# A change to a kernel

A Trainium2 kernel in raw Bass. Each change is traced through the code before it is run; then its result is given, and at the end why.

## The inputs

From the reference program:

~~~python
kernel_name = 'mk_conv_seq_d1_conv_nchw16_fcec8b'
_drawn_inputs = setup_inputs
def setup_inputs(seed: int = 0):
    np.random.seed(seed)
    _w = jnp.asarray
    def _rec_inputs():
        import jax
        import jax.numpy as jnp
        _gk = jax.random.key(seed)
        x = -0.003879 + 1.002 * jax.random.normal(jax.random.fold_in(_gk, 1), (1, 16, 88, 88), jnp.float32)
        return x
    x = _rec_inputs()
    def _L0_conv_setup():
        import jax, jax.numpy as jnp
        import numpy as np
        NMEM, NSEQ, C, WF, HF = (30, 16, 256, 22, 22)
        WL, HL = (88, 88)
        ALPHA = 20.0
        def _bilinear(x, size):
            return jax.image.resize(x, x.shape[:-2] + tuple(size), method='bilinear', antialias=False)
        key = jax.random.key(seed)
        k1, k2, k3, k4 = jax.random.split(key, 4)
        return {'test_scores': jax.random.normal(k1, (1, NSEQ, WL, HL), jnp.float32), 'train_labels': jax.random.uniform(k2, (NMEM, NSEQ, WL, HL), jnp.float32), 'test_feat': jax.random.normal(k3, (1, NSEQ, C, WF, HF), jnp.float32), 'train_feats': jax.random.normal(k4, (NMEM, NSEQ, C, WF, HF), jnp.float32), 'softmax_temp': jnp.full((1,), 50.0, jnp.float32)}
    _L0_conv_all = _L0_conv_setup()
    _L0_conv_in = {k: v for k, v in _L0_conv_all.items() if k in ('train_labels', 'test_feat', 'train_feats', 'softmax_temp', )}
    del _L0_conv_all
    return {
        "x": x,
        "L0_conv_train_labels": _L0_conv_in["train_labels"],
        "L0_conv_test_feat": _L0_conv_in["test_feat"],
        "L0_conv_train_feats": _L0_conv_in["train_feats"],
        "L0_conv_softmax_temp": _L0_conv_in["softmax_temp"],
    }
def setup_inputs(seed=0):
    import zlib
    import numpy as np
    out = dict(_drawn_inputs(seed))
    spreads = {}
    factors = {'L0_conv_train_labels': 6.938, 'L0_conv_test_feat': 6.713, 'L0_conv_train_feats': 6.945}
    for name, (base, spread) in spreads.items():
        noise = np.random.default_rng([zlib.crc32(name.encode()), seed]).standard_normal(out[name].shape)
        drawn = base * np.exp(spread * noise) if base else spread * noise
        out[name] = jnp.asarray(drawn.astype(out[name].dtype))
    for name, factor in factors.items():
        out[name] = (out[name] * factor).astype(out[name].dtype)
    return out
~~~

## The kernel

This version passes the check below.

~~~python
from contextlib import ExitStack
import concourse.bass as bass
from concourse import mybir
ALU = mybir.AluOpType
ACT = mybir.ActivationFunctionType
AX = mybir.AxisListType
F32 = mybir.dt.float32
F32R = mybir.dt.float32r
BF16 = mybir.dt.bfloat16
I32 = mybir.dt.int32
P = 128
NMEM, NSEQ, C, WF, HF = 30, 16, 256, 22, 22
WL, HL = 88, 88
PIX = WF * HF
CC = C // P
JT = 4
JP = PIX // JT
U = 6
BODIES = NMEM // U
PAIRS = NMEM * NSEQ
TWO = 2 * NMEM
SLOT = NMEM + 1
NCOL = NSEQ * SLOT
RAW = 20
SUM = 10
RK = 4
LAB = 4
TSC = 3
PART = 3
BANKS = 6
SQUARE = 16
SCALE = 3
ROUND = 2
SPREAD = 4
LABELS = 2
FIN = 5
STEPS = 3
RSQ = 2 + 3 * STEPS
MAGIC = 0x5F3759DF
LIMIT = 64.0
ALPHA = 20.0
GX = HF + 1
UPS = 4
ROUND_DONE = 64
MAPS_DONE = 160
MIX = 9
def upsampling():
    import numpy as np
    up = np.zeros((5, WF, 3, WL), np.float32)
    for o in range(WL):
        at = (o + 0.5) * WF / WL - 0.5
        lo = int(np.floor(at))
        f = at - lo
        y0, y1 = max(lo, 0), min(lo + 1, WF - 1)
        if y0 == y1:
            up[0, y0, 0, o], up[1, y0, 1, o], up[0, y0, 2, o] = 1.0, 2.0, 1.0
        else:
            up[0, y0, 0, o], up[0, y1, 0, o], up[2, y0, 0, o] = (1 - f) ** 2, f * f, 2 * f * (1 - f)
            up[1, y0, 1, o], up[1, y1, 1, o] = 2 * (1 - f) ** 2, 2 * f * f
            up[3, y0, 1, o] = up[4, y0, 1, o] = 2 * f * (1 - f)
            up[0, y0, 2, o], up[0, y1, 2, o] = 1 - f, f
    return up.reshape(5 * WF, 3 * WL)
def along():
    import numpy as np
    w = np.zeros((5, GX, UPS), np.float32)
    for x in range(GX):
        for k in range(UPS):
            h = (k + 0.5) / UPS
            h = 1.0 if x == 0 else 0.0 if x == GX - 1 else h
            w[:, x, k] = ((1 - h) ** 2 / (NMEM - 1), h * h / (NMEM - 1), h * (1 - h) / (NMEM - 1), 1 - h, h)
    return w.reshape(1, 5 * GX * UPS)
def build(nc, x, labels, test_feat, train_feats, temp, c_up, c_along, out):
    with ExitStack() as ctx:
        def sb(name, shape, dt=F32):
            return ctx.enter_context(nc.sbuf_tensor(name, shape, dt))
        def sem(name):
            return ctx.enter_context(nc.semaphore(name))
        raw_all = sb("raw_all", [P, RAW, CC, PIX])
        raw = [raw_all[:, s] for s in range(RAW)]
        sq_all = sb("sq_all", [P, 2, CC, PIX])
        sq = [sq_all[:, s] for s in range(2)]
        sumsq = sb("sumsq", [P, SUM, PIX])
        rkb = [sb(f"rkb{s}", [P, PIX]) for s in range(RK)]
        tsc_all = sb("tsc_all", [P, TSC, CC, PIX])
        tsc = [tsc_all[:, s] for s in range(TSC)]
        hi_all = sb("hi_all", [P, PART * CC * PIX], F32R)
        lo_all = sb("lo_all", [P, PART * CC * PIX], F32R)
        hi, lo = ([part[:, s * CC * PIX:(s + 1) * CC * PIX].rearrange("p (c k) -> p c k", c=CC) for s in range(PART)]
                  for part in (hi_all, lo_all))
        te_both = sb("te_both", [P, 2, CC, PIX])
        te_raw, te_sc = te_both[:, 0], te_both[:, 1]
        te_ss = sb("te_ss", [P, PIX])
        te_rkb = sb("te_rkb", [P, PIX])
        te_hi = sb("te_hi", [P, 2 * CC * PIX], F32R)
        te_lo = sb("te_lo", [P, 2 * CC * PIX], F32R)
        first6 = sb("first6", [P, 32])
        first7 = sb("first7", [P, 32])
        hots = sb("hots", [P, 64])
        root_r = sb("root_r", [P, JP])
        rk_rows = sb("rk_rows", [P, JP])
        rkd = nc.dram_tensor("rkd", (2, 7, PIX), F32, kind="Internal").ap()
        lab_rows = sb("lab_rows", [60, PIX])
        lab_down = sb("lab_down", [60, PIX // 2])
        labb = [sb(f"labb{s}", [JP, PIX]) for s in range(LAB)]
        labd = nc.dram_tensor("labd", (2, NMEM, PIX), F32, kind="Internal").ap()
        junk = [sb(f"junk{t}", [JP, PIX], BF16) for t in range(JT)]
        den = sb("den", [JP, 2, JT * NMEM])
        num = sb("num", [JP, 2, JT * NMEM])
        rden = sb("rden", [JP, JT * NMEM])
        quot = sb("quot", [JP, JT, SLOT])
        dsum = sb("dsum", [JP, JT])
        tops = sb("tops", [JP, JT])
        lows = sb("lows", [JP, JT])
        tempc = sb("tempc", [P, 1])
        bias = sb("bias", [P, 1])
        hot = sb("hot", [1, 1], I32)
        GP = 5 * WF
        quotd = nc.dram_tensor("quotd", (2, PIX, SLOT), F32, kind="Internal").ap()
        one = sb("one", [GP, HF, SLOT])
        other = sb("other", [GP, HF, SLOT])
        prods = sb("prods", [GP, HF, NMEM])
        gram = sb("gram", [GP, HF])
        up = sb("up", [GP, 3, WL])
        ways = sb("ways", [WL, 5, GX * UPS])
        lines = sb("lines", [WL, 3, HF + 2])
        terms = sb("terms", [WL, 5, GX * UPS])
        both = sb("both", [WL, GX * UPS])
        spreads = sb("spreads", [WL, GX * UPS])
        means = sb("means", [WL, GX * UPS])
        ones = sb("ones", [WL, GX * UPS])
        inverse = sb("inverse", [WL, HL])
        certain = sb("certain", [WL, HL])
        xin = sb("xin", [WL, HL])
        blend = sb("blend", [WL, HL])
        psum = [ctx.enter_context(nc.psum_tensor(f"banks{h}", [P, 4, 512], F32)) for h in range(2)]
        s_bank = [psum[b // 4][0:JP, b % 4, 0:PIX] for b in range(BANKS)]
        n_bank = psum[1][:, 2]
        line_bank = psum[1][0:WL, 3, 0:3 * HF].rearrange("p (k x) -> p k x", k=3)
        te_bank = psum[1][:, 3, 0:PIX]
        n_sum, n_y, n_z = (n_bank[:, k * P:k * P + JP] for k in range(3))
        const_in, lab_in, te_in, x_in = sem("const_in"), sem("lab_in"), sem("te_in"), sem("x_in")
        tr_in = [sem(f"tr_in{s}") for s in range(RAW)]
        rk_out, labd_out, te_rkb_in, quot_out, maps_in = (sem(k) for k in ("rk_out", "labd_out", "te_rkb_in", "quot_out", "maps_in"))
        rkb_in = [sem(f"rkb_in{s}") for s in range(RK)]
        labb_in = [sem(f"labb_in{s}") for s in range(LAB)]
        inited = sem("inited")
        squared, added, normed, root, mulled, rounded, rest = (
            sem(k) for k in ("squared", "added", "normed", "root", "mulled", "rounded", "rest"))
        te_squared, te_added, te_heated, te_scaled, te_rounded, te_ready = (
            sem(k) for k in ("te_squared", "te_added", "te_heated", "te_scaled", "te_rounded", "te_ready"))
        scored, exped, summed = sem("scored"), sem("exped"), sem("summed")
        lab_sum, divided = sem("lab_sum"), sem("divided")
        hot_ready, maxed, lowered = sem("hot_ready"), sem("maxed"), sem("lowered")
        paired, summed_up, lined, evened, mixed, inverted, certified, blended = (
            sem(k) for k in ("paired", "summed_up", "lined", "evened", "mixed", "inverted", "certified", "blended"))
        out_done = sem("out_done")
        SCORED0, SUMMED0, DIVIDED0 = 2 * JT, BANKS, FIN
        tr_v = train_feats.rearrange("m n (p c) h w -> m n p c (h w)", c=CC)
        te_v = test_feat.rearrange("o n (p c) h w -> (o n) p c (h w)", c=CC)
        lab_v = labels.rearrange("m n (h y r) x -> n h m y r x", h=2, r=UPS)
        def lab_of(region):
            return region[0:60].rearrange("p (y r x) -> p y r x", y=WF // 2, r=2)
        lab_first = lab_of(raw_all[:, RAW - 2:RAW].rearrange("p u c k -> p (u c k)"))
        lab_later = lab_of(te_both[:, :, :, :].rearrange("p u c k -> p (u c k)"))
        def slots():
            for s in range(TWO):
                yield s, s // NMEM, s % NMEM // U, s % U
        def either(eng, sequences):
            eng.wait_ge(hot_ready, 1)
            is_hot = eng.value_load(hot[0:1, 0:1], min_val=0, max_val=1)
            with eng.If(is_hot == 0):
                sequences(guarded=False)
            with eng.Else():
                sequences(guarded=True)
        block = ctx.enter_context(nc.Block())
        @block.sync
        def _(sp):
            def load(s, m, n):
                sp.dma_start(raw[s % RAW], tr_v[m, n]).then_inc(tr_in[s % RAW], 16)
            def labels_of(region, n):
                for h in range(2):
                    sp.dma_start(region[30 * h:30 * h + NMEM], lab_v[n, h, :, :, 1:3, :]).then_inc(lab_in, 16)
            def keep_labels(n, par):
                sp.wait_ge(lab_sum, n * 2 + 2)
                for h in range(2):
                    sp.dma_start(labd[par, :, h * (PIX // 2):(h + 1) * (PIX // 2)],
                                 lab_down[30 * h:30 * h + NMEM, :]).then_inc(labd_out, 16)
            def keep_roots(b, par, n_rows):
                sp.wait_ge(root, b * RSQ + RSQ)
                for g in range(4):
                    sp.dma_start(rkd[par, 0:n_rows, g * JP:(g + 1) * JP], rk_rows[32 * g:32 * g + n_rows, :]).then_inc(rk_out, 16)
            def spread(s, b):
                sp.dma_start(rkb[s % RK][:, :], rkd[b % 2, s % U:s % U + 1, :].broadcast_to((P, PIX))).then_inc(rkb_in[s % RK], 16)
            def spread_test(b):
                sp.dma_start(te_rkb[:, :], rkd[b % 2, 6:7, :].broadcast_to((P, PIX))).then_inc(te_rkb_in, 16)
            def spread_labels(s, par):
                sp.dma_start(labb[s % LAB][:, :],
                             labd[par, s % NMEM:s % NMEM + 1, :].broadcast_to((JP, PIX))).then_inc(labb_in[s % LAB], 16)
            def keep_quotients(n, par):
                sp.wait_ge(divided, n * FIN + (DIVIDED0 + FIN))
                for t in range(JT):
                    sp.dma_start(quotd[par, t * JP:(t + 1) * JP, :], quot[:, t, :]).then_inc(quot_out, 16)
            def neighbours(par, kind):
                whole = quotd[par].rearrange("(y x) m -> y x m", y=WF)
                at = kind * WF
                if kind == 4:
                    sp.dma_start(one[at:at + WF, 0:HF - 1, :], whole[:, 1:HF, :]).then_inc(maps_in, 16)
                else:
                    sp.dma_start(one[at:at + WF, :, :], whole).then_inc(maps_in, 16)
                dx, dy = ((0, 0), (1, 0), (0, 1), (1, 1), (0, 1))[kind]
                sp.dma_start(other[at:at + WF - dy, 0:HF - dx, :], whole[dy:WF, dx:HF, :]).then_inc(maps_in, 16)
            def load_scores(n):
                sp.wait_ge(blended, n * 2 + 2)
                sp.dma_start(xin[:, :], x[0, (n + (NSEQ - 1)) % NSEQ]).then_inc(x_in, 16)
            def keep_result(n):
                sp.wait_ge(blended, n * 2 + 4)
                sp.dma_start(out[0, (n + (NSEQ - 1)) % NSEQ], blend[:, :]).then_inc(out_done, 16)
            for done, many in ((quot_out, ROUND_DONE), (maps_in, MAPS_DONE), (x_in, 16), (out_done, 16)):
                sp.sem_inc(done, many)
            sp.dma_start(tempc[:, :], temp.rearrange("(o t) -> o t", o=1).broadcast_to((P, 1))).then_inc(const_in, 16)
            sp.dma_start(te_raw, te_v[0]).then_inc(te_in, 16)
            sp.dma_start(up[:, :, :], c_up.rearrange("p (k y) -> p k y", k=3)).then_inc(const_in, 16)
            sp.dma_start(ways[:, :, :].rearrange("p k x -> p (k x)"), c_along.broadcast_to((WL, 5 * GX * UPS))).then_inc(const_in, 16)
            for q in range(U):
                load(q, q, 0)
            labels_of(lab_first, 0)
            for q in range(U, RAW - 2):
                load(q, q, 0)
            sp.wait_ge(lab_sum, 1)
            for q in range(RAW - 2, RAW):
                load(q, q, 0)
            keep_labels(0, 0)
            keep_roots(0, 0, 7)
            sp.wait_ge(labd_out, 32)
            for q in range(LABELS):
                spread_labels(q, 0)
            sp.wait_ge(rk_out, 64)
            spread_test(0)
            for q in range(SPREAD):
                spread(q, 0)
            with sp.Fori(0, NSEQ // 2) as n2:
                for s, par, i, u in slots():
                    q, n = n2 * TWO + s, n2 * 2 + par
                    b = s // U + 1
                    if u == 0:
                        sp.wait_ge(mulled, q + SCALE)
                        keep_roots(n2 * (TWO // U) + b, b % 2, 7 if i == 2 else U)
                    if u == U - SPREAD:
                        sp.wait_ge(rk_out, (n2 * (TWO // U) + b) * 64 + 64)
                        if i == 2:
                            spread_test(b)
                    sp.wait_ge(mulled, q + 1)
                    spread(s + SPREAD, (s + SPREAD) // U)
                    if (s + LABELS) % NMEM == 0:
                        sp.wait_ge(labd_out, n * 32 + 64)
                    sp.wait_ge(summed, q * JT + (SUMMED0 + JT * (LABELS - LAB + 1)))
                    spread_labels(s + LABELS, (s + LABELS) // NMEM % 2)
                    load(s + RAW, (s + RAW) % NMEM, (n2 * 2 + (s + RAW) // NMEM) % NSEQ)
                    if i == 0 and u == 1:
                        sp.wait_ge(te_ready, n + 1)
                        sp.dma_start(te_raw, te_v[(n + 1) % NSEQ]).then_inc(te_in, 16)
                    if i == 3 and u == 3:
                        sp.wait_ge(te_ready, n + 2)
                        labels_of(lab_later, (n + 1) % NSEQ)
                    if i == 4 and u == 2:
                        keep_labels(n + 1, 1 - par)
                    if i == 0 and u == 2:
                        keep_quotients(n, par)
                    if i == 0 and u == 4:
                        sp.wait_ge(quot_out, n * ROUND_DONE + 2 * ROUND_DONE)
                        sp.wait_ge(paired, n + 1)
                        sp.wait_ge(lined, n + 1)
                    if i == 0 and u >= 4 or i == 1 and u in (1, 3, 4):
                        neighbours(par, u - 4 if i == 0 else 2 + (1, 3, 4).index(u))
                    if i == 1 and u == 5:
                        load_scores(n)
                    if i == 4 and u == 1:
                        keep_result(n)
            load_scores(NSEQ)
            keep_quotients(NSEQ, 0)
            sp.wait_ge(quot_out, NSEQ * ROUND_DONE + 2 * ROUND_DONE)
            sp.wait_ge(paired, NSEQ + 1)
            sp.wait_ge(lined, NSEQ + 1)
            for kind in range(5):
                neighbours(0, kind)
            keep_result(NSEQ)
            for s in range(RAW):
                sp.wait_ge(tr_in[s], (PAIRS // RAW + 1) * 16)
            for q in range(PAIRS, PAIRS + SPREAD):
                sp.wait_ge(rkb_in[q % RK], (q // RK + 1) * 16)
            for q in range(PAIRS, PAIRS + LABELS):
                sp.wait_ge(labb_in[q % LAB], (q // LAB + 1) * 16)
            sp.wait_ge(out_done, (NSEQ + 2) * 16)
        @block.scalar
        def _(act):
            def square(q, s, loads):
                act.wait_ge(tr_in[s % RAW], loads * 16)
                if not isinstance(q, int) or q >= 2:
                    act.wait_ge(added, q - 1)
                act.activation(sq[s % 2], raw[s % RAW], ACT.Square).then_inc(squared, 1)
            def round_up(q, s):
                act.wait_ge(mulled, q + 1)
                if not isinstance(q, int) or q >= PART:
                    act.wait_ge(scored, q * JT + (SCORED0 - JT * (PART - 1)))
                act.copy(hi[s % PART], tsc[s % TSC]).then_inc(rounded, 1)
            def column(of, par, s, t):
                return of[:, par, t * NMEM + s % NMEM:t * NMEM + s % NMEM + 1]
            def exps(q, s, par, t, guarded):
                bank = s_bank[(s * JT + t) % BANKS]
                if guarded:
                    act.wait_ge(lowered, q * JT + (t + 1))
                    act.activation(bank, bank, ACT.Exp, bias=lows[:, t:t + 1], accum_out=column(den, par, s, t)).then_inc(exped, 1)
                else:
                    act.wait_ge(scored, q * JT + (SCORED0 + t + 1))
                    act.activation(bank, bank, ACT.Exp, accum_out=column(den, par, s, t)).then_inc(exped, 1)
            def square_test(n):
                act.wait_ge(te_in, n * 16 + 16)
                act.activation(te_sc, te_raw, ACT.Square).then_inc(te_squared, 1)
            def heat_test(n):
                act.wait_ge(evened, n + 1)
                act.wait_ge(te_rkb_in, n * 16 + 16)
                act.wait_ge(const_in, 48)
                act.activation(te_bank, te_rkb[:, :], ACT.Copy, scale=tempc[:, 0:1]).then_inc(te_heated, 1)
            def round_test(n, par):
                act.wait_ge(te_scaled, n * CC + CC)
                act.copy(te_hi[:, par * (CC * PIX):(par + 1) * (CC * PIX)], te_sc.rearrange("p c k -> p (c k)")).then_inc(te_rounded, 1)
            def even(n):
                act.wait_ge(lined, n + 2)
                act.wait_ge(mixed, n * MIX + MIX)
                act.copy(lines[:, :, 1:HF + 1], line_bank).then_inc(evened, 1)
            def certify(n):
                act.wait_ge(inverted, n + 2)
                act.wait_ge(blended, n * 2 + 2)
                act.activation(certain[:, :], inverse[:, :], ACT.Exp, scale=ALPHA, bias=bias[0:WL, 0:1]).then_inc(certified, 1)
            act.sem_inc(evened, 1)
            act.sem_inc(certified, 1)
            square_test(0)
            for q in range(SQUARE):
                square(q, q, 1)
            heat_test(0)
            round_test(0, 0)
            for q in range(ROUND):
                round_up(q, q)
            def sequences(guarded):
                with act.Fori(0, NSEQ // 2) as n2:
                    for s, par, i, u in slots():
                        q, n = n2 * TWO + s, n2 * 2 + par
                        if i == 0 and u == 0:
                            act.wait_ge(divided, n * FIN + DIVIDED0)
                        exps(q, s, par, 0, guarded)
                        square(q + SQUARE, s + SQUARE, n2 * (TWO // RAW) + ((s + SQUARE) // RAW + 1))
                        exps(q, s, par, 1, guarded)
                        exps(q, s, par, 2, guarded)
                        round_up(q + ROUND, s + ROUND)
                        exps(q, s, par, 3, guarded)
                        if i == 1 and u == 0:
                            square_test(n + 1)
                        if i == 2 and u == 3:
                            even(n)
                        if i == 2 and u == 4:
                            heat_test(n + 1)
                        if i == 2 and u == 5:
                            round_test(n + 1, 1 - par)
                        if i == 3 and u == 3:
                            certify(n)
            either(act, sequences)
            even(NSEQ)
            certify(NSEQ)
        @block.gpsimd
        def _(pool):
            pool.memset(first7[:, :], 1.0).then_inc(inited, 1)
            pool.memset(first6[:, :], 1.0).then_inc(inited, 1)
            pool.memset(hots[:, :], 0.0).then_inc(inited, 1)
            pool.memset(one[:, :, :], 0.0).then_inc(inited, 1)
            pool.memset(other[:, :, :], 0.0).then_inc(inited, 1)
            pool.memset(lines[:, :, :], 0.0).then_inc(inited, 1)
            pool.memset(ones[:, :], 1.0).then_inc(inited, 1)
            pool.wait_ge(inited, 3)
            pool.memset(first7[:, 1:7], 0.0).then_inc(inited, 1)
            pool.memset(first6[:, 1:6], 0.0).then_inc(inited, 1)
            pool.memset(hots[:, 31:32], 1.0).then_inc(inited, 1)
            pool.memset(bias[:, :], -ALPHA).then_inc(inited, 1)
            pool.memset(den[:, 1, :], 1.0).then_inc(inited, 1)
            pool.memset(num[:, 1, :], 1.0).then_inc(inited, 1)
            def add(q, s, bodies=0):
                pool.wait_ge(squared, q + 1)
                if s >= SUM:
                    pool.wait_ge(normed, bodies + ((s - SUM) // U + 1))
                pool.tensor_tensor(sumsq[:, s % SUM, :], sq[s % 2][:, 0, :], sq[s % 2][:, 1, :], ALU.add).then_inc(added, 1)
            def scale(q, s, loads):
                pool.wait_ge(rkb_in[s % RK], loads * 16)
                if not isinstance(q, int) or q >= TSC:
                    pool.wait_ge(rest, q - (TSC - 1))
                pool.tensor_tensor(tsc[s % TSC], raw[s % RAW], rkb[s % RK][:, :].rearrange("p (o k) -> p o k", o=1).broadcast_to((P, CC, PIX)),
                                  ALU.mult).then_inc(mulled, 1)
            def add_test(n):
                pool.wait_ge(te_squared, n + 1)
                pool.tensor_tensor(te_ss[:, :], te_sc[:, 0, :], te_sc[:, 1, :], ALU.add).then_inc(te_added, 1)
            def rest_test(n, par):
                pool.wait_ge(te_rounded, n + 1)
                at = slice(par * (CC * PIX), (par + 1) * (CC * PIX))
                pool.tensor_tensor(te_lo[:, at], te_sc.rearrange("p c k -> p (c k)"), te_hi[:, at].bitcast(F32),
                                   ALU.subtract).then_inc(te_ready, 1)
            def pair_up(n):
                pool.wait_ge(maps_in, n * MAPS_DONE + 2 * MAPS_DONE)
                pool.wait_ge(summed_up, n + 1)
                pool.tensor_tensor(prods[:, :, :], one[:, :, 0:NMEM], other[:, :, 0:NMEM], ALU.mult).then_inc(paired, 1)
            def phases(ap):
                return ap.rearrange("p (x k) -> p x k", k=UPS)
            def weigh(n, k):
                if k == 0:
                    pool.wait_ge(evened, n + 2)
                    pool.wait_ge(inverted, n + 1)
                    pool.wait_ge(blended, n * 2 + 2)
                line, x0 = ((0, 0), (0, 1), (1, 0), (2, 0), (2, 1))[k]
                seen = lines[:, line, x0:x0 + GX].rearrange("p (x o) -> p x o", o=1).broadcast_to((WL, GX, UPS))
                pool.tensor_tensor(phases(terms[:, k, :]), phases(ways[:, k, :]), seen, ALU.mult).then_inc(mixed, 1)
            def gather(n, k):
                done = n * MIX + MIX
                if k == 0:
                    pool.wait_ge(mixed, done + 2)
                    pool.tensor_tensor(both[:, :], terms[:, 0, :], terms[:, 1, :], ALU.add).then_inc(mixed, 1)
                elif k == 1:
                    pool.wait_ge(mixed, done + 6)
                    pool.tensor_tensor(spreads[:, :], both[:, :], terms[:, 2, :], ALU.add).then_inc(mixed, 1)
                    pool.wait_ge(mixed, done + 7)
                    pool.tensor_tensor(spreads[:, :], spreads[:, :], ones[:, :], ALU.add).then_inc(mixed, 1)
                else:
                    pool.wait_ge(mixed, done + 5)
                    pool.tensor_tensor(means[:, :], terms[:, 3, :], terms[:, 4, :], ALU.add).then_inc(mixed, 1)
            def finish(n):
                pool.wait_ge(certified, n + 2)
                pool.wait_ge(mixed, n * MIX + 2 * MIX)
                pool.tensor_tensor(certain[:, :], certain[:, :], means[:, 2:2 + HL], ALU.mult).then_inc(blended, 1)
                pool.wait_ge(blended, n * 2 + 3)
                pool.wait_ge(x_in, n * 16 + 32)
                pool.wait_ge(out_done, n * 16 + 16)
                pool.tensor_tensor(blend[:, :], certain[:, :], xin[:, :], ALU.add).then_inc(blended, 1)
            pool.wait_ge(inited, 13)
            pool.sem_inc(paired, 1)
            pool.sem_inc(mixed, MIX)
            pool.sem_inc(blended, 2)
            add_test(0)
            for q in range(SQUARE):
                add(q, q)
            for q in range(SCALE):
                scale(q, q, 1)
            rest_test(0, 0)
            with pool.Fori(0, NSEQ // 2) as n2:
                for s, par, i, u in slots():
                    q, n = n2 * TWO + s, n2 * 2 + par
                    add(q + SQUARE, s + SQUARE, n2 * (TWO // U))
                    scale(q + SCALE, s + SCALE, n2 * (TWO // RK) + ((s + SCALE) // RK + 1))
                    if i == 1 and u == 0:
                        add_test(n + 1)
                    if i == 2 and u == 0:
                        pair_up(n)
                    if i == 2 and u == 4:
                        weigh(n, 0)
                        weigh(n, 1)
                        weigh(n, 2)
                    if i == 2 and u == 5:
                        weigh(n, 3)
                        weigh(n, 4)
                        gather(n, 0)
                    if i == 3 and u == 0:
                        gather(n, 1)
                        gather(n, 2)
                    if i == 3 and u == 0:
                        rest_test(n + 1, 1 - par)
                    if i == 3 and u == 5:
                        finish(n)
            pair_up(NSEQ)
            for k in range(5):
                weigh(NSEQ, k)
            for k in range(3):
                gather(NSEQ, k)
            finish(NSEQ)
        @block.vector
        def _(dve):
            def inverse_root(b, step):
                done = b * RSQ + step
                bits = root_r[:, :].bitcast(I32)
                if step == 0:
                    dve.wait_ge(normed, b + 1)
                    dve.tensor_scalar(n_y.bitcast(I32), n_sum.bitcast(I32), 1, None, ALU.arith_shift_right).then_inc(root, 1)
                    return
                dve.wait_ge(root, done)
                if step == 1:
                    dve.tensor_scalar(bits, n_y.bitcast(I32), -1.0, float(MAGIC), ALU.mult, ALU.add).then_inc(root, 1)
                elif step % 3 == 2:
                    dve.tensor_tensor(n_y, n_sum, root_r[:, :], ALU.mult).then_inc(root, 1)
                elif step % 3 == 0:
                    dve.scalar_tensor_tensor(out=n_z, in0=n_y, scalar=-0.5, in1=root_r[:, :], op0=ALU.mult, op1=ALU.mult).then_inc(root, 1)
                else:
                    if step == RSQ - 1 and not (isinstance(b, int) and b == 0):
                        dve.wait_ge(rk_out, b * 64)
                    dve.scalar_tensor_tensor(out=rk_rows[:, :] if step == RSQ - 1 else root_r[:, :], in0=n_z, scalar=1.5, in1=root_r[:, :],
                                             op0=ALU.add, op1=ALU.mult).then_inc(root, 1)
            def take_rest(q, s):
                dve.wait_ge(rounded, q + 1)
                dve.tensor_tensor(lo[s % PART], tsc[s % TSC], hi[s % PART].bitcast(F32), ALU.subtract).then_inc(rest, 1)
            def scale_test(n, c):
                if c == 0:
                    dve.wait_ge(te_heated, n + 1)
                dve.tensor_tensor(te_sc[:, c, :], te_raw[:, c, :], te_bank, ALU.mult).then_inc(te_scaled, 1)
            def add_labels(region, n):
                dve.wait_ge(lab_in, n * 32 + 32)
                mid = region.rearrange("p y r (x q) -> p y r x q", q=UPS)
                half = lab_rows[:, :].rearrange("p (y x q) -> p y x q", x=HF, q=2)
                dve.tensor_tensor(half, mid[:, :, 0, :, 1:3], mid[:, :, 1, :, 1:3], ALU.add).then_inc(lab_sum, 1)
                dve.wait_ge(lab_sum, n * 2 + 1)
                if not isinstance(n, int):
                    dve.wait_ge(labd_out, n * 32)
                dve.tensor_tensor(lab_down[:, :].rearrange("p (y x) -> p y x", x=HF), half[:, :, :, 0], half[:, :, :, 1],
                                  ALU.add).then_inc(lab_sum, 1)
            def weigh(q, s, par, t):
                dve.wait_ge(exped, q * JT + (t + 1))
                at = t * NMEM + s % NMEM
                dve.tensor_tensor_reduce(out=junk[t][:, :], in0=s_bank[(s * JT + t) % BANKS], in1=labb[s % LAB][:, :], scale=1.0, scalar=0.0,
                                         op0=ALU.mult, op1=ALU.add, accum_out=num[:, par, at:at + 1]).then_inc(summed, 1)
            def lower(q, s, t):
                dve.wait_ge(scored, q * JT + (SCORED0 + t + 1))
                dve.tensor_reduce(tops[:, t:t + 1], s_bank[(s * JT + t) % BANKS], AX.X, ALU.max).then_inc(maxed, 1)
                dve.wait_ge(maxed, q * JT + (t + 1))
                dve.tensor_scalar(lows[:, t:t + 1], tops[:, t:t + 1], -1.0, None, ALU.mult).then_inc(lowered, 1)
            def finish(n, par):
                done = n * FIN + DIVIDED0
                each = quot[:, :, 0:NMEM]
                dve.wait_ge(summed, n * (NMEM * JT) + SUMMED0)
                dve.reciprocal(rden[:, :], den[:, par, :]).then_inc(divided, 1)
                dve.wait_ge(divided, done + 1)
                dve.wait_ge(quot_out, n * ROUND_DONE + ROUND_DONE)
                dve.scalar_tensor_tensor(out=each, in0=num[:, par, :].rearrange("p (t m) -> p t m", t=JT), scalar=0.25,
                                         in1=rden[:, :].rearrange("p (t m) -> p t m", t=JT), op0=ALU.mult, op1=ALU.mult).then_inc(divided, 1)
                dve.wait_ge(divided, done + 2)
                dve.tensor_reduce(dsum[:, :], each, AX.X, ALU.add).then_inc(divided, 1)
                dve.wait_ge(divided, done + 3)
                dve.tensor_scalar(quot[:, :, NMEM], dsum[:, :], 1.0 / NMEM, None, ALU.mult).then_inc(divided, 1)
                dve.wait_ge(divided, done + 4)
                dve.tensor_tensor(each, each, quot[:, :, NMEM:SLOT].broadcast_to((JP, JT, NMEM)), ALU.subtract).then_inc(divided, 1)
            def sum_up(n):
                dve.wait_ge(paired, n + 2)
                dve.wait_ge(lined, n + 1)
                dve.tensor_reduce(gram[:, :], prods[:, :, :], AX.X, ALU.add).then_inc(summed_up, 1)
            def invert(n):
                dve.wait_ge(mixed, n * MIX + 2 * MIX)
                dve.wait_ge(certified, n + 1)
                dve.reciprocal(inverse[:, :], spreads[:, 2:2 + HL]).then_inc(inverted, 1)
            dve.sem_inc(divided, DIVIDED0)
            dve.sem_inc(summed_up, 1)
            dve.sem_inc(inverted, 1)
            dve.sem_inc(summed, SUMMED0)
            dve.wait_ge(const_in, 48)
            dve.tensor_scalar(hot[:, :], tempc[0:1, :], tempc[0:1, 0:1], LIMIT * LIMIT, ALU.mult, ALU.is_gt).then_inc(hot_ready, 1)
            add_labels(lab_first, 0)
            for step in range(RSQ):
                inverse_root(0, step)
            for c in range(CC):
                scale_test(0, c)
            for q in range(ROUND):
                take_rest(q, q)
            for step in range(RSQ):
                inverse_root(1, step)
            dve.wait_ge(inited, 13)
            def sequences(guarded):
                with dve.Fori(0, NSEQ // 2) as n2:
                    for s, par, i, u in slots():
                        q, n = n2 * TWO + s, n2 * 2 + par
                        dve.wait_ge(summed, q * JT + SUMMED0)
                        dve.wait_ge(labb_in[s % LAB], n2 * (TWO // LAB * 16) + (s // LAB * 16 + 16))
                        for t in range(JT):
                            if guarded:
                                lower(q, s, t)
                            weigh(q, s, par, t)
                            if t == 2:
                                take_rest(q + ROUND, s + ROUND)
                            if u >= 3 and (u - 3) * JT + t < RSQ:
                                inverse_root(n2 * (TWO // U) + (s // U + 2), (u - 3) * JT + t)
                        if i == 0 and u == 1:
                            finish(n, 1 - par)
                        if i == 2 and u == 1:
                            sum_up(n)
                        if i == 2 and u >= 4:
                            scale_test(n + 1, u - 4)
                        if i == 3 and u == 2:
                            invert(n)
                        if i == 4 and u == 0:
                            add_labels(lab_later, n + 1)
            either(dve, sequences)
            finish(NSEQ, 1)
            sum_up(NSEQ)
            invert(NSEQ)
        @block.tensor
        def _(pe):
            pe.sem_inc(scored, SCORED0)
            def norm(b, s, test):
                pe.wait_ge(added, b * U + U)
                if test is not None:
                    pe.wait_ge(te_added, test + 1)
                if not (isinstance(b, int) and b == 0):
                    pe.wait_ge(root, b * RSQ)
                rows = U if test is None else U + 1
                for r in range(rows):
                    for g in range(4):
                        at = slice(g * JP, (g + 1) * JP)
                        mm = pe.matmul(n_bank[32 * g:32 * g + 32, 0:JP],
                                       (first6 if test is None else first7)[:, :] if r == 0 else hots[:, 31 - r:63 - r],
                                       te_ss[:, at] if r == U else sumsq[:, (s + r) % SUM, at],
                                       start=(r == 0), stop=(r == rows - 1))
                mm.then_inc(normed, 1)
            def te_part(part, par, c, t):
                at = (par * CC + c) * PIX + t * JP
                return part[:, at:at + JP]
            def scores(q, s, par, t):
                if t == 0:
                    pe.wait_ge(rest, q + 1)
                pe.wait_ge(summed, q * JT + (t + 1))
                for k, (te, c, part) in enumerate([(te_hi, 0, hi), (te_hi, 0, lo), (te_hi, 1, hi), (te_hi, 1, lo),
                                                   (te_lo, 0, hi), (te_lo, 1, hi)]):
                    mm = pe.matmul(s_bank[(s * JT + t) % BANKS], te_part(te, par, c, t), part[s % PART][:, c, :],
                                   start=(k == 0), stop=(k == 5))
                mm.then_inc(scored, 1)
            def lay_lines(n):
                pe.wait_ge(summed_up, n + 2)
                pe.wait_ge(maps_in, n * MAPS_DONE + 2 * MAPS_DONE)
                pe.wait_ge(evened, n + 1)
                pe.wait_ge(te_scaled, n * CC + CC)
                for k in range(3):
                    mm = pe.matmul(line_bank[:, k, :], up[:, k, :], gram[:, :] if k < 2 else one[:, :, NMEM], start=True, stop=True)
                mm.then_inc(lined, 1)
            pe.sem_inc(lined, 1)
            pe.wait_ge(const_in, 48)
            pe.wait_ge(inited, 10)
            norm(0, 0, 0)
            norm(1, U, None)
            with pe.Fori(0, NSEQ // 2) as n2:
                for s, par, i, u in slots():
                    q, n = n2 * TWO + s, n2 * 2 + par
                    if i == 0 and u == 0:
                        pe.wait_ge(te_ready, n + 1)
                    for t in range(JT):
                        scores(q, s, par, t)
                    if u == 2:
                        norm(n2 * (TWO // U) + (s // U + 2), (s // U + 2) * U, n + 1 if i == 1 else None)
                        if i == 2:
                            lay_lines(n)
            lay_lines(NSEQ)
_INS = ["x", "L0_conv_train_labels", "L0_conv_test_feat", "L0_conv_train_feats", "L0_conv_softmax_temp"]
def kernel(**inputs):
    import numpy as np
    import concourse.bacc as bacc
    from concourse.bass_utils import run_bass_kernel_spmd
    nc = bacc.Bacc("TRN2", target_bir_lowering=False, num_devices=1)
    arrays = {name: np.ascontiguousarray(inputs[name]) for name in _INS}
    arrays |= {"c_up": upsampling(), "c_along": along()}
    args = [nc.dram_tensor(name, a.shape, mybir.dt.from_np(a.dtype), kind="ExternalInput").ap() for name, a in arrays.items()]
    out = nc.dram_tensor("out", (1, NSEQ, WL, HL), F32, kind="ExternalOutput").ap()
    build(nc, *args, out)
    r = run_bass_kernel_spmd(nc, [arrays], core_ids=[0])
    return r.results[0]["out"]
~~~

## The check

Each version is built for the chip and then run in the instruction-level simulator with its race detector on. The run must end, and the outputs must be finite and agree with the reference within bounds. A version can fail by a data race, a semaphore race, a deadlock, NaN or inf, wrong values, a read of memory that it has not written, or a refusal by the build. The simulator fills memory that was never written with NaN and refuses most reads of bytes that still belong to an earlier tile.

## Change 1, to the kernel above

~~~diff
--- before.py
+++ after.py
@@ -26,12 +26,14 @@
 RK = 4
 LAB = 4
 TSC = 3
-PART = 3
+HI = 4
+LO = 3
 BANKS = 6
 SQUARE = 16
-SCALE = 3
-ROUND = 2
-SPREAD = 4
+SCALE = 4
+ROUND = 3
+REST = 2
+SPREAD = 5
 LABELS = 2
 FIN = 5
 STEPS = 3
@@ -83,10 +85,10 @@
         rkb = [sb(f"rkb{s}", [P, PIX]) for s in range(RK)]
         tsc_all = sb("tsc_all", [P, TSC, CC, PIX])
         tsc = [tsc_all[:, s] for s in range(TSC)]
-        hi_all = sb("hi_all", [P, PART * CC * PIX], F32R)
-        lo_all = sb("lo_all", [P, PART * CC * PIX], F32R)
-        hi, lo = ([part[:, s * CC * PIX:(s + 1) * CC * PIX].rearrange("p (c k) -> p c k", c=CC) for s in range(PART)]
-                  for part in (hi_all, lo_all))
+        hi_all = sb("hi_all", [P, HI * CC * PIX], F32R)
+        lo_all = sb("lo_all", [P, LO * CC * PIX], F32R)
+        hi, lo = ([part[:, s * CC * PIX:(s + 1) * CC * PIX].rearrange("p (c k) -> p c k", c=CC) for s in range(many)]
+                  for part, many in ((hi_all, HI), (lo_all, LO)))
         te_both = sb("te_both", [P, 2, CC, PIX])
         te_raw, te_sc = te_both[:, 0], te_both[:, 1]
         te_ss = sb("te_ss", [P, PIX])
@@ -103,7 +105,6 @@
         lab_down = sb("lab_down", [60, PIX // 2])
         labb = [sb(f"labb{s}", [JP, PIX]) for s in range(LAB)]
         labd = nc.dram_tensor("labd", (2, NMEM, PIX), F32, kind="Internal").ap()
-        junk = [sb(f"junk{t}", [JP, PIX], BF16) for t in range(JT)]
         den = sb("den", [JP, 2, JT * NMEM])
         num = sb("num", [JP, 2, JT * NMEM])
         rden = sb("rden", [JP, JT * NMEM])
@@ -237,30 +238,33 @@
             sp.wait_ge(rk_out, 64)
             spread_test(0)
             for q in range(SPREAD):
+                if q >= RK:
+                    sp.wait_ge(mulled, q - RK + 1)
                 spread(q, 0)
+            keep_roots(1, 1, U)
             with sp.Fori(0, NSEQ // 2) as n2:
                 for s, par, i, u in slots():
                     q, n = n2 * TWO + s, n2 * 2 + par
                     b = s // U + 1
-                    if u == 0:
-                        sp.wait_ge(mulled, q + SCALE)
-                        keep_roots(n2 * (TWO // U) + b, b % 2, 7 if i == 2 else U)
+                    sp.wait_ge(mulled, q + (SPREAD - RK + 1))
                     if u == U - SPREAD:
                         sp.wait_ge(rk_out, (n2 * (TWO // U) + b) * 64 + 64)
                         if i == 2:
                             spread_test(b)
-                    sp.wait_ge(mulled, q + 1)
                     spread(s + SPREAD, (s + SPREAD) // U)
                     if (s + LABELS) % NMEM == 0:
                         sp.wait_ge(labd_out, n * 32 + 64)
                     sp.wait_ge(summed, q * JT + (SUMMED0 + JT * (LABELS - LAB + 1)))
                     spread_labels(s + LABELS, (s + LABELS) // NMEM % 2)
                     load(s + RAW, (s + RAW) % NMEM, (n2 * 2 + (s + RAW) // NMEM) % NSEQ)
+                    if u == U - 1:
+                        sp.wait_ge(mulled, q + 1)
+                        keep_roots(n2 * (TWO // U) + (b + 1), (b + 1) % 2, 7 if i == 1 else U)
                     if i == 0 and u == 1:
-                        sp.wait_ge(te_ready, n + 1)
+                        sp.wait_ge(te_ready, n * CC + CC)
                         sp.dma_start(te_raw, te_v[(n + 1) % NSEQ]).then_inc(te_in, 16)
                     if i == 3 and u == 3:
-                        sp.wait_ge(te_ready, n + 2)
+                        sp.wait_ge(te_ready, n * CC + 2 * CC)
                         labels_of(lab_later, (n + 1) % NSEQ)
                     if i == 4 and u == 2:
                         keep_labels(n + 1, 1 - par)
@@ -274,7 +278,7 @@
                         neighbours(par, u - 4 if i == 0 else 2 + (1, 3, 4).index(u))
                     if i == 1 and u == 5:
                         load_scores(n)
-                    if i == 4 and u == 1:
+                    if i == 4 and u == 3:
                         keep_result(n)
             load_scores(NSEQ)
             keep_quotients(NSEQ, 0)
@@ -290,6 +294,7 @@
                 sp.wait_ge(rkb_in[q % RK], (q // RK + 1) * 16)
             for q in range(PAIRS, PAIRS + LABELS):
                 sp.wait_ge(labb_in[q % LAB], (q // LAB + 1) * 16)
+            sp.wait_ge(rk_out, (PAIRS // U + 2) * 64)
             sp.wait_ge(out_done, (NSEQ + 2) * 16)
         @block.scalar
         def _(act):
@@ -300,9 +305,9 @@
                 act.activation(sq[s % 2], raw[s % RAW], ACT.Square).then_inc(squared, 1)
             def round_up(q, s):
                 act.wait_ge(mulled, q + 1)
-                if not isinstance(q, int) or q >= PART:
-                    act.wait_ge(scored, q * JT + (SCORED0 - JT * (PART - 1)))
-                act.copy(hi[s % PART], tsc[s % TSC]).then_inc(rounded, 1)
+                if not isinstance(q, int) or q >= HI:
+                    act.wait_ge(scored, q * JT + (SCORED0 - JT * (HI - 1)))
+                act.copy(hi[s % HI], tsc[s % TSC]).then_inc(rounded, 1)
             def column(of, par, s, t):
                 return of[:, par, t * NMEM + s % NMEM:t * NMEM + s % NMEM + 1]
             def exps(q, s, par, t, guarded):
@@ -359,9 +364,9 @@
                             even(n)
                         if i == 2 and u == 4:
                             heat_test(n + 1)
-                        if i == 2 and u == 5:
+                        if i == 3 and u == 0:
                             round_test(n + 1, 1 - par)
-                        if i == 3 and u == 3:
+                        if i == 3 and u == 5:
                             certify(n)
             either(act, sequences)
             even(NSEQ)
@@ -396,11 +401,11 @@
             def add_test(n):
                 pool.wait_ge(te_squared, n + 1)
                 pool.tensor_tensor(te_ss[:, :], te_sc[:, 0, :], te_sc[:, 1, :], ALU.add).then_inc(te_added, 1)
-            def rest_test(n, par):
-                pool.wait_ge(te_rounded, n + 1)
-                at = slice(par * (CC * PIX), (par + 1) * (CC * PIX))
-                pool.tensor_tensor(te_lo[:, at], te_sc.rearrange("p c k -> p (c k)"), te_hi[:, at].bitcast(F32),
-                                   ALU.subtract).then_inc(te_ready, 1)
+            def rest_test(n, par, c):
+                if c == 0:
+                    pool.wait_ge(te_rounded, n + 1)
+                at = slice((par * CC + c) * PIX, (par * CC + c + 1) * PIX)
+                pool.tensor_tensor(te_lo[:, at], te_sc[:, c, :], te_hi[:, at].bitcast(F32), ALU.subtract).then_inc(te_ready, 1)
             def pair_up(n):
                 pool.wait_ge(maps_in, n * MAPS_DONE + 2 * MAPS_DONE)
                 pool.wait_ge(summed_up, n + 1)
@@ -443,9 +448,12 @@
             add_test(0)
             for q in range(SQUARE):
                 add(q, q)
-            for q in range(SCALE):
+            for q in range(TSC):
                 scale(q, q, 1)
-            rest_test(0, 0)
+            for c in range(CC):
+                rest_test(0, 0, c)
+            for q in range(TSC, SCALE):
+                scale(q, q, q // RK + 1)
             with pool.Fori(0, NSEQ // 2) as n2:
                 for s, par, i, u in slots():
                     q, n = n2 * TWO + s, n2 * 2 + par
@@ -458,17 +466,18 @@
                     if i == 2 and u == 4:
                         weigh(n, 0)
                         weigh(n, 1)
+                    if i == 2 and u == 5:
                         weigh(n, 2)
-                    if i == 2 and u == 5:
                         weigh(n, 3)
+                    if i == 3 and u == 0:
                         weigh(n, 4)
                         gather(n, 0)
-                    if i == 3 and u == 0:
+                    if i == 3 and u in (1, 2):
+                        rest_test(n + 1, 1 - par, u - 1)
+                    if i == 3 and u == 3:
                         gather(n, 1)
                         gather(n, 2)
-                    if i == 3 and u == 0:
-                        rest_test(n + 1, 1 - par)
-                    if i == 3 and u == 5:
+                    if i == 4 and u == 1:
                         finish(n)
             pair_up(NSEQ)
             for k in range(5):
@@ -499,7 +508,7 @@
                                              op0=ALU.add, op1=ALU.mult).then_inc(root, 1)
             def take_rest(q, s):
                 dve.wait_ge(rounded, q + 1)
-                dve.tensor_tensor(lo[s % PART], tsc[s % TSC], hi[s % PART].bitcast(F32), ALU.subtract).then_inc(rest, 1)
+                dve.tensor_tensor(lo[s % LO], tsc[s % TSC], hi[s % HI].bitcast(F32), ALU.subtract).then_inc(rest, 1)
             def scale_test(n, c):
                 if c == 0:
                     dve.wait_ge(te_heated, n + 1)
@@ -517,7 +526,7 @@
             def weigh(q, s, par, t):
                 dve.wait_ge(exped, q * JT + (t + 1))
                 at = t * NMEM + s % NMEM
-                dve.tensor_tensor_reduce(out=junk[t][:, :], in0=s_bank[(s * JT + t) % BANKS], in1=labb[s % LAB][:, :], scale=1.0, scalar=0.0,
+                dve.tensor_tensor_reduce(out=s_bank[(s * JT + t) % BANKS], in0=s_bank[(s * JT + t) % BANKS], in1=labb[s % LAB][:, :], scale=1.0, scalar=0.0,
                                          op0=ALU.mult, op1=ALU.add, accum_out=num[:, par, at:at + 1]).then_inc(summed, 1)
             def lower(q, s, t):
                 dve.wait_ge(scored, q * JT + (SCORED0 + t + 1))
@@ -558,7 +567,7 @@
                 inverse_root(0, step)
             for c in range(CC):
                 scale_test(0, c)
-            for q in range(ROUND):
+            for q in range(REST):
                 take_rest(q, q)
             for step in range(RSQ):
                 inverse_root(1, step)
@@ -573,8 +582,8 @@
                             if guarded:
                                 lower(q, s, t)
                             weigh(q, s, par, t)
-                            if t == 2:
-                                take_rest(q + ROUND, s + ROUND)
+                            if t == 0:
+                                take_rest(q + REST, s + REST)
                             if u >= 3 and (u - 3) * JT + t < RSQ:
                                 inverse_root(n2 * (TWO // U) + (s // U + 2), (u - 3) * JT + t)
                         if i == 0 and u == 1:
@@ -583,7 +592,7 @@
                             sum_up(n)
                         if i == 2 and u >= 4:
                             scale_test(n + 1, u - 4)
-                        if i == 3 and u == 2:
+                        if i == 3 and u == 4:
                             invert(n)
                         if i == 4 and u == 0:
                             add_labels(lab_later, n + 1)
@@ -616,9 +625,10 @@
                 if t == 0:
                     pe.wait_ge(rest, q + 1)
                 pe.wait_ge(summed, q * JT + (t + 1))
-                for k, (te, c, part) in enumerate([(te_hi, 0, hi), (te_hi, 0, lo), (te_hi, 1, hi), (te_hi, 1, lo),
-                                                   (te_lo, 0, hi), (te_lo, 1, hi)]):
-                    mm = pe.matmul(s_bank[(s * JT + t) % BANKS], te_part(te, par, c, t), part[s % PART][:, c, :],
+                high, low = hi[s % HI], lo[s % LO]
+                for k, (te, c, part) in enumerate([(te_hi, 0, high), (te_hi, 0, low), (te_hi, 1, high), (te_hi, 1, low),
+                                                   (te_lo, 0, high), (te_lo, 1, high)]):
+                    mm = pe.matmul(s_bank[(s * JT + t) % BANKS], te_part(te, par, c, t), part[:, c, :],
                                    start=(k == 0), stop=(k == 5))
                 mm.then_inc(scored, 1)
             def lay_lines(n):
@@ -638,7 +648,7 @@
                 for s, par, i, u in slots():
                     q, n = n2 * TWO + s, n2 * 2 + par
                     if i == 0 and u == 0:
-                        pe.wait_ge(te_ready, n + 1)
+                        pe.wait_ge(te_ready, n * CC + CC)
                     for t in range(JT):
                         scores(q, s, par, t)
                     if u == 2:
~~~

### Trace

**1. The diff, in order.**
- Constants: `PART` splits into `HI=4` and `LO=3`; `SCALE` 3→4, `ROUND` 2→3, new `REST=2`, `SPREAD` 4→5.
- `hi_all` gets four slots, `lo_all` keeps three; `junk` goes.
- sync: a wait on `mulled` before `spread(4)`, `keep_roots(1,1,U)` before the loop, later ones at `u == U-1`; `mulled` waits become `q+2` and `q+1`; `te_ready` counts by `CC`; `keep_result` at (i=4,u=3); a final `rk_out` wait.
- scalar: `round_up` uses `HI`; `round_test` at (3,0), `certify` at (3,5).
- gpsimd: `rest_test` split by c; `scale(3)` follows it; `weigh`, `gather` and `finish` move.
- vector: `lo[s % LO]`, `weigh` writes in place into `s_bank`, `take_rest` at t=0 with `REST`, `invert` at (3,4).
- tensor: `hi`/`lo` indexed apart; `te_ready` wait `n*CC+CC`.

**2. Space and names.** The extra `hi` slot is 2·484·4 = 3872 bytes. The removed `junk` was 4·484·2 = 3872 bytes. The sum does not grow. No printed line still uses `PART` or `junk`. A loop body has 60 slots: 60 is divisible by 4, 3 and 20, and 240 scores by 6, so slot and bank indices wrap consistently.

**3. Is the in-place product legal and ordered?** Output and `in0` are the same fp32 access pattern in PSUM, and `in1` is SBUF. The Trainium skill's PSUM page requires 4-byte VectorE writes and at most one PSUM tensor input, and both hold. Engines on the bank: `exps` finishes before `exped`, which `weigh` awaits. PE's next write awaits `summed >= q*JT+(t+1)`; less the initial 6, that is the weigh six scores back, the same bank. The next group opens with `start=(k == 0)`, so the leftover product is overwritten. Closed.

**4. The rkb ring with five spreads ahead.** Before the loop q=4 waits `mulled >= 1`, so `scale(0)` has read `rkb[0]`. In slot q, `spread(q+5)` fills `rkb[(q+1)%4]`, last read by `scale(q+1)`; the wait is `mulled >= q+2`. Exact. Each `rkb_in` semaphore has one DMA in flight. Pool's first loop scale, s+SCALE=4, waits 2·16 on `rkb_in[0]`, which matches `spread(0)` and `spread(4)`. At the end q=484 gives 122·16 on `rkb_in[0]`: 121 spreads for 0..480, plus 484. Correct.

**5. rkd and its parity.** At s=5, b=1, `keep_roots(2, 0)` overwrites batch 0. Its last reader is `spread(5)`, issued in slot 0, and `mulled >= 6` proves `scale(5)` saw it land. At s=1 the wait is `rk_out >= 128`, batches 0 and 1; batch 2 is issued only at s=5, so it cannot fill the count. `spread(6)` comes after that wait. Does the test row move with it? PE's `norm` with test at i=1 is batch 3; `keep_roots` at s=11 has b+1=3 and 7 rows; `spread_test(3)` runs at (2,1), s=13, after `rk_out >= 256`. For par=1 these are batch 8, parity 0, consistently. Row 6 of `rkd[0]`, read by `spread_test(0)`, is rewritten only then; te_rkb_in, heating, scaling and `te_ready` order it.
Last trip: s=59, n2=7 gives batch 81. Vector's last batch is 70+9+2=81. The final wait 82·64 matches batches 0..81.

**6. rk_rows.** The last step of batch b awaits `rk_out >= b*64`, so batch b-1 was stored. At s=5, batch 2 needs batch 1 stored, which the pre-loop `keep_roots(1,1,U)` did. No cycle: that call needs `root >= 22`; vector reaches it through `take_rest(0)` and `take_rest(1)`, which need only scales 0 and 1 and the test vector, all with DMAs already issued.

**7. Can sync blocking at u=5 hang?** In slot q it awaits vector's t=2 of the same slot. That needs `exped` for t=2, labels q (spread at q-2), `rounded >= q+3` (`round_up(q+2)`, scalar slot q-1), and `square(q+16)`, loaded at slot q-4. `scale(q+4)` needs `spread(q+4)`, issued at slot q-1. Nothing comes from sync after its own stop. Closed.

**8. tsc, hi and lo.** `scale(q)` awaits `rest >= q-2`, meaning `take_rest(q-3)` is done; its rounding precedes it. `round_up(4)` awaits scored 16-4=12; less the initial 8, scores(0) is complete: `hi[0]` free. Its old vector reader precedes those scores through `rest`.
Is `lo` freed early by moving to t=0? In slot 1, `take_rest(3)` writes `lo[0]`, read by scores(0). `weigh(1,0)` awaited `exped >= 5`; that exp awaited scored 13, real score five. PE matmuls complete in program order, so the four of q=0 are done. The order holds in both hot and cold branches.
Progress: `take_rest(2)` in slot 0 needs `rounded >= 3`, supplied by three pre-loop roundings. The third needs `mulled >= 3`, supplied before pool's `rest_test`. Pool's `scale(3)` needs `rest >= 1`, vector's first rest. In the loop, scalar's `round_up(q+3)` needs pool slot q-1, whose scale needs `take_rest(q)`, vector slot q-2. No cycle.

**9. Test vector.** Each `rest_test` increments once per c, so vector n is ready at 2n+2; PE at (0,0) and sync at (0,1) wait exactly that. At (3,3), 2n+4 covers n+1 before labels overwrite `te_both`; pool did both halves at (3,1),(3,2). `round_test` at (3,0) follows both `scale_test` calls at (2,4),(2,5). It writes the other parity of `te_hi`, last read by sequence n-1, and scalar has seen scores of n. Slice (par·2+c)·484 agrees with `te_part`.

**10. The map pipeline.** Order on pool remains weigh 0..4, gather 0, 1, 2: nine `mixed` increments. Gather 0 waits done+2, gather 1 done+6 (five plus one) and done+7, gather 2 done+5. All are reached before their wait. Pool ends gather at (3,3), vector inverts at (3,4), scalar certifies at (3,5), pool finishes at (4,1), sync stores at (4,3). Does any stage wait ahead? Pool (3,3) needs scalar's square of (3,3) and vector rests of (3,2), none later. `finish` also needs `x_in >= n*16+32`, loaded at (1,5), and the previous result's `out_done`. The next `weigh` awaits `blended >= 2n+2`, so `means`, `terms` and `spreads` are free. The tail calls keep the counts.

**11. Weighing.** No fault was found. The riskiest new accesses are the in-place PSUM write in `weigh`, closed by PE's `summed` wait, and the earlier `lo` write, closed by `dve.wait_ge(exped, ...)` ahead of it. The remaining risk is a transitive order missed among many moved waits. The forecast is a pass.

Verdict before the run: it passes the check (chance of passing: 90 in 100).

### Result

The version passed the check. It also gave the right result on a Trainium2 chip.

## Why change 1 passed

A near version failed with a semaphore race:

~~~text
SemaphoreRace: The program ends on core 0 but no engine of the core is ordered after these semaphore increments. Wait for each on core 0 before the program ends (a plain Pool drain also waits for Pool's own DMAs):
  semaphore $124 rk_out: SP (I-1336) (incremented it to 5200), SP (I-1337) (incremented it to 5216), SP (I-1338) (incremented it to 5232), SP (I-1339) (incremented it to 5248)
~~~

From that version to this one:

~~~diff
--- before.py
+++ after.py
@@ -247,9 +247,9 @@
                     q, n = n2 * TWO + s, n2 * 2 + par
                     b = s // U + 1
+                    sp.wait_ge(mulled, q + (SPREAD - RK + 1))
                     if u == U - SPREAD:
                         sp.wait_ge(rk_out, (n2 * (TWO // U) + b) * 64 + 64)
                         if i == 2:
                             spread_test(b)
-                    sp.wait_ge(mulled, q + (SPREAD - RK + 1))
                     spread(s + SPREAD, (s + SPREAD) // U)
                     if (s + LABELS) % NMEM == 0:
@@ -295,4 +295,5 @@
             for q in range(PAIRS, PAIRS + LABELS):
                 sp.wait_ge(labb_in[q % LAB], (q // LAB + 1) * 16)
+            sp.wait_ge(rk_out, (PAIRS // U + 2) * 64)
             sp.wait_ge(out_done, (NSEQ + 2) * 16)
         @block.scalar
~~~

Moving `keep_roots` from `u == 0` to `u == U - 1`, one batch ahead, most easily breaks at the end of the program. The last slot, s=59 with n2=7, stores batch 81. The last wait on `rk_out` inside the loop is at s=55, with b=10: (70 + 10)·64 + 64 = 5184, which covers batches 0 to 80. The four DMAs of batch 81 raise the semaphore to 5200, 5216, 5232 and 5248 after that.

The near version had nothing later to wait for them. Its message names exactly these four SP increments, I-1336 to I-1339. The added `sp.wait_ge(rk_out, (PAIRS // U + 2) * 64)` asks for (80 + 2)·64 = 5248 and orders the end after all of them.

The kernel before the change needed no such line. Its last stored batch was 80, at s=54, and the wait at s=56 (`u == U - SPREAD` with SPREAD 4) already asked for 81·64 = 5184.

Within the loop, each row store of batch b+1 follows `sp.wait_ge(mulled, q + 1)`, so the old rows of that parity have been spread and used. The pre-loop `keep_roots(1, 1, U)` supplies batch 1 for the wait of 128 at s=1.

The trace in hindsight. The forecast was right. Step 5 decided it: it counted batches 0 to 81 and matched them to the final wait, 82·64 = 5248. It did not add that the loop's own last wait stops at 5184, which is why the final line is needed. The recount of the other figures (3872 bytes, 122·16 on `rkb_in[0]`, scored 12 and 13, `root >= 22`) agrees with the code. Step 11 ranked the PSUM write and the `lo` write as riskiest and left out the end of the program. The run settles its doubt about a missed transitive order for this checker, and the chip run gave the right result.

To carry over. When a DMA store in a loop is moved later or one batch ahead, compute the last value its semaphore reaches and the last value any wait asks for; if the first is larger, add a wait for it at the end of the program (a plain Pool drain also waits for Pool's own DMAs).
